# A change to a kernel

A Trainium2 kernel in raw Bass. Each change is traced through the code before it is run; then its result is given, and at the end why.

## The inputs

From the reference program:

~~~python
kernel_name = 'mk_adaln_d1_jaxref_r8_43ea11'
~~~

The reference program's inputs, by name, type and shape:

~~~text
L0_attn_x: float32 [4, 512, 256]
L0_attn_wq: float32 [256, 256]
L0_attn_wk: float32 [256, 64]
L0_attn_wv: float32 [256, 64]
L0_attn_wo: float32 [256, 256]
L0_ffn_gate_w: float32 [16, 256]
L0_ffn_expert_up_w: float32 [16, 352, 256]
L0_ffn_expert_down_w: float32 [16, 256, 176]
L0_ffn_shared_up_w: float32 [704, 256]
L0_ffn_shared_down_w: float32 [256, 352]
L0_c: float32 [4, 256]
L0_wmod: float32 [256, 1536]
~~~

## The kernel

This version passes the check below. Parts that the changes do not touch are left out, as marked.

~~~python
from contextlib import ExitStack
import numpy as np
import concourse.bass as bass
from concourse import mybir
P = 128
ALU = mybir.AluOpType
ACT = mybir.ActivationFunctionType
AX = mybir.AxisListType
F32 = mybir.dt.float32
I32 = mybir.dt.int32
U32 = mybir.dt.uint32
BF16 = mybir.dt.bfloat16
B, T, D = 4, 512, 256
NH, NKV, HD = 32, 8, 8
REP = NH // NKV
DC = D // P
QT = T // P
NT = B * QT
GH = NKV // 2
HH = NH // 2
E, I = 16, 176
G, TOPG, TOPK = 4, 2, 4
# ... lines 23 to 28 stand in the diff
NEG = -1e30
REGION = B * T + P
TILES = B * T * TOPK // P + E - 1
# ... lines 32 to 36 left out
SCALE = float(HD) ** -0.5
SA, CA, GA, SB, CB, GB = (DC * n for n in range(6))
HALVES = 2 * B
GROUPS = [(q, kt) for q in range(QT) for kt in (q, *range(q))]
NG = len(GROUPS)
E_TOT = NG * GH
FIRST = {q: GROUPS.index((q, q)) for q in range(QT)}
S_HEADS = {0: 4, 1: 2, 2: 1, 3: 1}
S_PAIRS = {q: HH // (2 * S_HEADS[q]) for q in range(QT)}
S_BASE = {q: sum(S_PAIRS[k] for k in range(q)) for q in range(QT)}
S_TOT = sum(S_PAIRS.values())
WEIGH = {n: (1, n + 8) if n < 2 else (0, n - 2) for n in range(NG)}
LEAVE = {1: (1, 3), 2: (0, 0), 4: (0, 1), 7: (0, 2)}
# ... lines 50 to 56 stand in the diff
    y_sum = [nc.dram_tensor(f"y_sum{i}", (B * T + P, D), F32, kind="Internal").ap() for i in range(2)]
    y_values = nc.dram_tensor("y_values", (2, GH, REP, HD, T), F32, kind="Internal").ap()
    y_totals = nc.dram_tensor("y_totals", (2, GH * REP, T), F32, kind="Internal").ap()
    y_inverse = nc.dram_tensor("y_inverse", (2, GH * REP, T), F32, kind="Internal").ap()
    with ExitStack() as ctx:
        def sb(name, shape, dt=F32):
            return ctx.enter_context(nc.sbuf_tensor(name, shape, dt))
        def sem(name):
            return ctx.enter_context(nc.semaphore(name))
        bank = ctx.enter_context(nc.psum_tensor("bank", [P, 8, 512], F32))
# ... lines 67 to 69 left out
        earlier = sb("earlier", [P, E, E], BF16)
        before_bf = sb("before_bf", [P, P], BF16)
# ... lines 72 to 77 stand in the diff
        wo_sb = sb("wo_sb", [P, 2, D])
        ln_st = sb("ln_st", [P, QT, 6])
# ... lines 80 to 82 left out
        arena = sb("arena", [P, ARENA])
        def region(start):
            place = [start]
            def take(*dims, dt=F32):
                n = int(np.prod(dims))
                words = n // 2 if dt == BF16 else n
                piece = arena[:, place[0]:place[0] + words]
                place[0] += words
                assert place[0] <= arena.shape[1]
                if dt != F32:
                    piece = piece.bitcast(dt)
                names = "abcd"[:len(dims)]
                return piece.rearrange(f"p ({' '.join(names)}) -> p {' '.join(names)}", **dict(zip(names, dims)))
            return take
        take = region(0)
        probs = take(SLOTS, GH, T)
        Q = [take(HH, T, dt=BF16) for i in range(QBUF)]
        K = [take(GH, T, dt=BF16) for i in (2, 0, 1)]
        K = [K[1], K[2], K[0]]
        take = region(23552)
        ws_up = take(DC, 4 * I)
        ws_down = take(3, D)
        fill = take(ROW)
# ... lines 106 to 112 stand in the diff
        prod = Yp[0].rearrange("p (i d) -> p i d", i=2)
        negm = [sb(f"negm{s}", [P, QT, HH]) for s in range(2)]
        nm_row = sb("nm_row", [HH, P])
        nm_row2 = sb("nm_row2", [HH, P])
        nm_res = sb("nm_res", [HH, P])
        nm_parts = [sb(f"nm_parts{i}", [HH, PARTS, P], BF16) for i in range(2)]
        nm_rows = [nm_row, nm_row2]
        take = region(0)
        wmod_sb = take(DC, 6 * D)
        parts = [region(at_)(3, PARTS, T, dt=BF16) for at_ in (16384, 23552)]
        take = region(26001)
        hT = [take(DC, T) for i in range(2)]
        res = take(3, T)
# ... lines 126 to 130 left out
        take = region(O_AT)
# ... lines 132 to 136 left out
        take = region(0)
        y_back = take(B, 2, QT, D)
        take = region(0)
# ... lines 140 to 142 left out
        take = region(V_AT)
# ... lines 144 to 163 left out
        slots = sb("slots", [P, NT, TOPK], U32)
# ... lines 165 to 169 left out
        tile_row = sb("tile_row", [1, TILES], I32)
        tile_expert = sb("tile_expert", [1, TILES], I32)
# ... lines 172 to 178 stand in the diff
            pos_done pos_used routed run_done table rows_out pad_out cleared tx_done xT_ready up_done silu_done
# ... lines 180 to 186 stand in the diff
        y_out = [sem("y_out0"), sem("y_out1")]
        y_in = [sem("y_in0"), sem("y_in1")]
        t_in = [sem("t_in0"), sem("t_in1")]
        i_out = [sem("i_out0"), sem("i_out1")]
# ... lines 191 to 200 left out
        def above(eng, signal, count):
            if count > 0:
                eng.wait_ge(signal, count)
        def layer_norm(dve, b, to):
# ... lines 205 to 218 left out
            last.then_inc(s["xn_ready"], 1)
        MISC, OBANK = 7, 6
# ... lines 221 to 230 left out
                    misc_use["project", u // 2 - 1, w] = len(misc_use)
# ... lines 232 to 241 stand in the diff
            for t in range(b0 * QT, b1 * QT):
# ... lines 243 to 249 left out
            for t in range(b0 * QT, b1 * QT):
                last = nc.vector.scalar_tensor_tensor(out=rows[:, t, 0:D], in0=X[:, t, :], scalar=norm_mv[:, t, 0:1],
                                                      in1=gate_bc[:, t // QT, 3, :], op0=ALU.subtract, op1=ALU.mult)
            last.then_inc(s["centred"], 1)
        def deviation2(act, b0, b1):
            act.wait_ge(s["norm_mv"], 1 + (b0 > 0))
            nc.scalar.activation(norm_sd[:, b0 * QT:b1 * QT], norm_mv[:, b0 * QT:b1 * QT, 1], ACT.Sqrt,
                                 bias=eps[:, :]).then_inc(s["ln_sdev"], 1)
        def norm_end(dve, b0, b1):
# ... lines 259 to 262 left out
            for t in range(b0 * QT, b1 * QT):
                last = nc.vector.scalar_tensor_tensor(out=rows[:, t, 0:D], in0=rows[:, t, 0:D],
                                                      scalar=norm_rs[:, t:t + 1], in1=gate_bc[:, t // QT, 2, :],
# ... lines 266 to 271 stand in the diff
                          ("tile128", TILES), ("partition", 1)):
# ... lines 273 to 275 left out
        xt_in = [sem(f"xt_in{i}") for i in range(XT)]
        scat = [s["scat0"], s["scat1"]]
        back = [sem(f"y_back{b}") for b in range(B)]
        with nc.Block() as block:
            @block.sync
# ... lines 281 to 299 stand in the diff
                    n = QT * u + q
                    sp.wait_ge(s["nm_split"], 4 * n + 4)
                    for j in range(PARTS):
                        sp.dma_start(Q[u % QBUF][PR + j:PR + j + 1, :, q * P:q * P + P],
                                     nm_parts[q % 2][:, j, :]).then_inc(nm_in[q % 2], 16)
                def send_values(u):
                    h = u % 2
                    sp.wait_ge(s["o_free"], QT * u + QT)
                    above(sp, y_in[h], 32 * (u // 2))
                    for g in range(GH):
                        sp.dma_start(y_values[h, g].rearrange("r d t -> d r t"),
                                     O[h][32 * g:32 * g + HD, :, :]).then_inc(y_out[h], 16)
                        sp.dma_start(y_totals[h, g * REP:g * REP + REP, :].unsqueeze(0),
                                     O[h][32 * g + HD:32 * g + HD + 1, :, :]).then_inc(y_out[h], 16)
                def fetch_values(u):
# ... lines 315 to 319 left out
                    sp.dma_start(totals, y_totals[h].rearrange("n (a t) -> (n a) t", a=P // (GH * REP))).then_inc(t_in[h], 16)
                    sp.dma_start(Yp[0][:, :], y_values[h].rearrange("g r d t -> (g r d) t")).then_inc(y_in[h], 16)
                def spread_inverse(u):
# ... lines 323 to 327 left out
                    sp.dma_start(Yp[1][:, :], y_inverse[h].unsqueeze(1).to_broadcast([GH * REP, HD, T])).then_inc(y_in[h], 16)
# ... lines 329 to 336 left out
                    load_x(b)
# ... lines 338 to 371 stand in the diff
                        send_values(u - 1)
                    if u + 1 < HALVES:
# ... lines 374 to 385 stand in the diff
                        sp.dma_start(y_sum[1].rearrange("(t p) d -> p t d", p=P), zeros).then_inc(s["y_zero"], 16)
                        sp.dma_start(y_sum[0][NT * P:, :], fill[:, 0:D]).then_inc(s["y_zero"], 16)
# ... lines 388 to 393 left out
                sp.dma_start(Yp[1][:, :], y_totals[1].unsqueeze(1).to_broadcast([GH * REP, HD, T])).then_inc(y_in[1], 16)
# ... lines 395 to 410 left out
                sp.wait_ge(s["rows_out"], 16 * NT * TOPK)
# ... lines 412 to 428 left out
            def _(pe):
                def turn_x(b):
                    pe.wait_ge(s["xn_ready"], b + 1)
                    above(pe, s["h_ready"], DC * b)
                    for c in range(DC):
                        for i in range(QT):
                            last = nc.tensor.transpose(bank[:, c, i * P:i * P + P], xn[b % 2][:, i, c * P:c * P + P], ident[:, :])
# ... lines 436 to 453 stand in the diff
                    above(pe, s["misc_free"], b - 1)
                    for i in range(QT):
                        for c in range(DC):
                            last = nc.tensor.matmul(bank[:, 5, i * 64:i * 64 + 64], hT[b % 2][:, c, i * P:i * P + P],
                                                    wv_sb[:, c, :], start=(c == 0), stop=(c == DC - 1),
                                                    skip_group_check=True)
                    last.then_inc(s["qkv_done"], 1)
                def project_in(b):
                    project_k(b)
                    project_q(b, 0)
                    project_q(b, 1)
                    project_v(b)
                def gate_rows():
                    pe.wait_ge(s["wg_in"], 16)
                    for k in range(2):
                        for c in range(DC):
                            last = nc.tensor.matmul(bank[0:B, 6 + k, :], sc_sb[:, c, :],
                                                    wmod_sb[:, c, GA * P + 512 * k:GA * P + 512 * k + 512],
                                                    start=(c == 0), stop=(c == DC - 1))
                    last.then_inc(s["gate_mm"], 1)
                def scores_for_max(u, q, i):
                    b, h, k = u // 2, u % 2, u % QBUF
                    if (q, i) == (0, 0):
                        pe.wait_ge(q_in[k], 48 * (u // QBUF + 1))
                        pe.wait_ge(k_in[k], 48 * (u // QBUF + 1))
                    heads, n = S_HEADS[q], (q + 1) * P
                    pair = S_TOT * u + S_BASE[q] + i
# ... lines 481 to 492 left out
                def scores(u, n, g):
                    k, (q, kt) = u % QBUF, GROUPS[n]
                    if kt == q and g == 0:
                        pe.wait_ge(nm_in[q % 2], 48 * ((QT * u + q) // 2 + 1))
                    tile = E_TOT * u + GH * n + g
                    above(pe, s["st_free"], tile - 1)
                    nc.tensor.matmul(bank[:, 4 + tile % 2, :], K[k][0:KR, g, kt * P:kt * P + P],
                                     Q[k][0:KR, g * REP:g * REP + REP, q * P:q * P + P], start=True, stop=True,
                                     skip_group_check=True).then_inc(s["st_ready"], 1)
                def weigh_values(u, n):
                    b, h, (q, kt) = u // 2, u % 2, GROUPS[n]
                    pe.wait_ge(s["st_free"], E_TOT * u + GH * n + GH)
                    if kt == q:
# ... lines 506 to 512 stand in the diff
                def turn_max(u, q):
                    use = misc_use["turn", u, q]
                    pe.wait_ge(s["s_free"], S_TOT * u + S_BASE[q] + S_PAIRS[q])
                    above(pe, s["misc_free"], use)
                    if u == 0 and q < QT - 1:
                        pe.wait_ge(s["v_done"], q + 2)
                    nc.tensor.transpose(max_place(u, q), negm[u % 2][:, q, :], ident[:, :]).then_inc(s["misc_ready"], 1)
                def project(b, w):
                    use = misc_use["project", b, w]
                    pe.wait_ge(s["y_ready"], 2 * b + 2)
                    above(pe, s["misc_free"], use)
# ... lines 524 to 529 left out
                def half(u):
                    for n, (q, kt) in enumerate(GROUPS):
                        for g in range(GH):
# ... lines 533 to 543 left out
                            elif kt == q and g == 2 and u + 1 < HALVES:
# ... lines 545 to 554 left out
                last.then_inc(s["mod_done"], 1)
# ... lines 556 to 563 stand in the diff
                turn_x(3)
                pe.wait_ge(s["consts"], 1)
                pe.wait_ge(s["h_ready"], DC * B)
                for q in range(QT):
                    for i in range(S_PAIRS[q]):
                        pair = S_BASE[q] + i
                        if pair == 1:
                            pe.wait_ge(s["gate_rows"], 1)
                        scores_for_max(0, q, i)
                        if pair in (2, 13):
                            project_k(2 + pair // 13)
                        elif pair in (4, 15):
                            project_q(2 + pair // 15, 0)
                        elif pair in (6, 17):
                            project_q(2 + pair // 17, 1)
                        elif pair in (8, 19):
                            project_v(2 + pair // 19)
# ... lines 581 to 587 stand in the diff
                    half(u)
                pe.wait_ge(s["s_free"], S_TOT * HALVES)
                def turn(b):
# ... lines 591 to 594 left out
                    for c, k in enumerate((k0, k1)):
# ... lines 596 to 598 left out
                    last.then_inc(s["tr_done"], 1)
# ... lines 600 to 605 left out
                def logits(b):
                    _, k2 = turn_banks(b)
                    pe.wait_ge(s["h_ready"], DC * (B + b) + DC)
# ... lines 609 to 675 left out
                pe.wait_ge(s["ws_up_in"], 16)
                positions(0)
                for m in range(B):
# ... lines 679 to 693 left out
                    if m > 0:
                        pe.wait_ge(s["ws_in"], 48)
# ... lines 696 to 752 left out
            def _(act):
                def deviation(b):
                    act.wait_ge(s["ln_stats"], b + 1)
                    nc.scalar.activation(ln_sd[:, :], ln_mv[:, :, 1], ACT.Sqrt,
# ... lines 757 to 808 stand in the diff
                    act.wait_ge(s["av_done"], cum)
                    if q == 0:
                        above(act, y_out[h], 128 * (u // 2))
                    if (u, q) == (0, 0):
                        act.wait_ge(s["counted"], 1)
                        act.wait_ge(s["gate_out"], 16)
                    nc.scalar.activation(O[h][:, :, q * P:q * P + P],
                                         bank[:, OBANK, :].rearrange("p (r t) -> p r t", r=REP),
                                         ACT.Copy).then_inc(s["o_free"], 1)
                def half(u):
                    for n, (q, kt) in enumerate(GROUPS):
# ... lines 820 to 836 left out
                def out_of_psum_turned(b):
                    act.wait_ge(s["tr_done"], B + b + 1)
                    for c, k in enumerate(turn_banks(b)[0]):
                        nc.scalar.activation(h2T[:, c, b * T:b * T + T], bank[:, k, :], ACT.Copy).then_inc(s["h_ready"], 1)
                out_of_psum_turned(0)
                def logits_out(b):
                    act.wait_ge(s["lg_done"], b + 1)
                    nc.scalar.activation(logit[:, b * QT:b * QT + QT, :],
                                         bank[:, turn_banks(b)[1], 0:QT * E].rearrange("p (i e) -> p i e", i=QT),
                                         ACT.Copy).then_inc(s["lg_ready"], 1)
                def exponential(m):
                    act.wait_ge(s["subtracted"], m + 1)
                    nc.scalar.activation(rt[:, 0], rt[:, 0], ACT.Exp).then_inc(s["exp_l"], 1)
# ... lines 850 to 856 left out
                def store(n):
                    for h in range(2):
# ... lines 859 to 861 left out
                        nc.scalar.activation(y_shared[:, h], bank[:, 7 - h, :].rearrange("p (t d) -> p t d", t=2),
                                             ACT.Copy).then_inc(s["ys_ready"], 1)
# ... lines 864 to 886 left out
                def rows_out_of_psum(t):
                    act.wait_ge(s["tx_done"], t + 1)
                    above(act, s["up_done"], t - 1)
                    nc.scalar.activation(xT[t % 2].rearrange("p c n -> p (c n)"), bank[:, t % 2, 0:DC * P],
                                         ACT.Copy).then_inc(s["xT_ready"], 1)
# ... lines 892 to 895 left out
                def act_out_of_psum(t):
                    act.wait_ge(s["ta_done"], t + 1)
                    above(act, s["dn_done"], t - 1)
                    nc.scalar.activation(actT[t % 2][0:I2].rearrange("p c n -> p (c n)"), bank[0:I2, 4 + t % 2, 0:2 * P],
                                         ACT.Copy).then_inc(s["aT_ready"], 1)
# ... lines 901 to 912 left out
            def _(gp):
                n = [0]
                def step(ins):
                    n[0] += 1
                    ins.then_inc(s["pchain"], 1)
# ... lines 918 to 924 stand in the diff
                def mask(u, n, g):
                    block_ = probs[:, (NG * u + n) % SLOTS, g, :].rearrange("p (r t) -> p r t", r=REP)
                    gp.wait_ge(s["st_free"], E_TOT * u + GH * n + g + 1)
                    nc.gpsimd.affine_select(out=block_, in_=block_, compare_op=ALU.is_ge, fill=0.0, base=0,
                                            pattern=[[0, REP], [1, P]], channel_multiplier=-1).then_inc(s["p_ready"], 1)
                def split(u, q):
                    k = QT * u + q
                    row, to = nm_rows[q % 2], nm_parts[q % 2]
                    gp.wait_ge(s["misc_free"], misc_use["turn", u, q] + 1)
                    above(gp, nm_in[q % 2], 48 * (k // 2))
                    nc.gpsimd.tensor_copy(to[:, 0, :], row[:, :]).then_inc(s["nm_split"], 1)
                    gp.wait_ge(s["nm_split"], 4 * k + 1)
                    nc.gpsimd.tensor_tensor(nm_res[:, :], row[:, :], to[:, 0, :], ALU.subtract).then_inc(s["nm_split"], 1)
                    gp.wait_ge(s["nm_split"], 4 * k + 2)
                    nc.gpsimd.tensor_copy(to[:, 1, :], nm_res[:, :]).then_inc(s["nm_split"], 1)
                    gp.wait_ge(s["nm_split"], 4 * k + 3)
                    nc.gpsimd.tensor_tensor(to[:, 2, :], nm_res[:, :], to[:, 1, :], ALU.subtract).then_inc(s["nm_split"], 1)
                    gp.wait_ge(s["nm_split"], 4 * k + 4)
# ... lines 943 to 945 left out
                gp.wait_ge(s["const_done"], 1)
                for i in range(QBUF):
# ... lines 948 to 961 stand in the diff
                step(nc.gpsimd.affine_select(out=before_bf[:, :], in_=before_bf[:, :], compare_op=ALU.is_gt,
# ... lines 963 to 979 stand in the diff
                        for g in range(GH):
                            mask(u, FIRST[q], g)
                            if g == 2 and q == 0:
# ... lines 983 to 988 stand in the diff
                        gp.wait_ge(s["numbered"], 1)
                        nc.gpsimd.tensor_scalar(fill[:, D:D + 1].bitcast(U32), PLACE["partition"], float(B * T), None,
                                                ALU.add).then_inc(s["filled"], 1)
                        nc.gpsimd.tensor_copy(rows[:, :, D].bitcast(U32), PLACE["token"]).then_inc(s["numbered"], 1)
                        nc.gpsimd.tensor_copy(taken[:, :], PLACE["first"]).then_inc(s["numbered"], 1)
                gp.wait_ge(s["st_ready"], E_TOT * HALVES)
                gp.wait_ge(s["numbered"], 3)
                for m in range(B):
                    gp.wait_ge(s["routed"], m + 1)
                    for i in range(QT):
                        for k in range(TOPK):
                            t = m * QT + i
                            gp.indirect_dma_start(x_rows, bass.IndirectOffsetOnAxis(ap=slots[:, t, k:k + 1], axis=0),
                                                  rows[:, t, :], None).then_inc(s["rows_out"], 16)
                def add_rows(t):
                    gp.wait_ge(s["yo_ready"], t + 1)
                    above(gp, scat[t % 2], 16 * (t // 2))
                    gp.indirect_dma_start(y_sum[t % 2],
                                          bass.IndirectOffsetOnAxis(ap=xt[t % XT][:, D:D + 1].bitcast(U32), axis=0),
                                          yo[t % YO], None, compute_op=ALU.add).then_inc(scat[t % 2], 16)
                gp.wait_ge(s["y_zero"], 32)
                for h in range(2):
                    gp.wait_ge(ys_out[h], 16 * B)
# ... lines 1012 to 1014 left out
            def _(dve):
                def norm(b):
# ... lines 1017 to 1028 stand in the diff
                    for k, g_ps in enumerate(gates):
                        nc.vector.tensor_scalar(row_sgn[0:B, k, :], g_ps, 0.0, 2.0, ALU.is_ge, ALU.mult)
                        last = nc.vector.tensor_scalar(row_abs[0:B, k, :], g_ps, -1.0, 0.25, ALU.mult, ALU.max)
                    link(dve, last)
                    for k, g_ps in enumerate(gates):
                        last = nc.vector.tensor_tensor(row_abs[0:B, k, :], g_ps, row_abs[0:B, k, :], ALU.max)
                    nc.vector.tensor_copy(row_mod[0:B, 2, :], bank[0:B, 6, D:2 * D])
                    link(dve, nc.vector.tensor_scalar(row_mod[0:B, 3, :], bank[0:B, 7, 0:D], 1.0, None, ALU.add))
                    nc.vector.scalar_tensor_tensor(out=row_mod[0:B, 0:2, :], in0=row_sgn[0:B], scalar=-1.0,
                                                   in1=row_abs[0:B], op0=ALU.add,
                                                   op1=ALU.mult).then_inc(s["gate_rows"], 1)
                def maxima(u, q, i):
                    heads, n = S_HEADS[q], (q + 1) * P
                    pair = S_TOT * u + S_BASE[q] + i
                    buf = first_bank(u, pair)
                    dve.wait_ge(s["s_ready"], pair + 1)
# ... lines 1045 to 1047 left out
                def take_max(u, q):
# ... lines 1049 to 1051 left out
                    nc.vector.tensor_copy(nm_rows[q % 2][:, :], max_place(u, q)).then_inc(s["misc_free"], 1)
# ... lines 1053 to 1058 left out
                def residual(b, w):
                    use = misc_use["project", b, w]
                    if (b, w) == (0, 0):
                        dve.wait_ge(s["gate_bc"], 16)
# ... lines 1063 to 1070 left out
                def half(u):
                    for n, (q, kt) in enumerate(GROUPS):
                        for g in range(GH):
# ... lines 1074 to 1079 left out
                            elif kt == q and g == 2 and u + 1 < HALVES:
# ... lines 1081 to 1086 left out
                                residual(u // 2 - 1, g // 2)
                            if u == HALVES - 1 and (n, g) == (1, 0):
# ... lines 1089 to 1094 stand in the diff
                nc.vector.tensor_copy(mod[:, SA:SA + DC, :], mod_ps[:, SA:SA + DC, :]).then_inc(s["mod_used"], 1)
# ... lines 1096 to 1105 stand in the diff
                        pair = S_BASE[q] + i
                        maxima(0, q, i)
                        if pair in (9, 20):
                            residue(2 + pair // 20)
# ... lines 1110 to 1123 left out
                def before(v, k, to):
                    mine = v[:, :, 0:k].unsqueeze(3).to_broadcast([P, QT, k, k])
# ... lines 1126 to 1134 left out
                def begin(m):
# ... lines 1136 to 1138 left out
                    nc.vector.tensor_tensor(expd, lg, over(mx, E), ALU.subtract).then_inc(s["subtracted"], 1)
# ... lines 1140 to 1198 left out
                    step(nc.vector.tensor_tensor(n, taken[:, :], PLACE["first"], ALU.subtract))
# ... lines 1200 to 1297 left out
~~~

## The check

Each version is built for the chip and then run in the instruction-level simulator with its race detector on. The run must end, and the outputs must be finite and agree with the reference within bounds. A version can fail by a data race, a semaphore race, a deadlock, NaN or inf, wrong values, a read of memory that it has not written, or a refusal by the build. The simulator fills memory that was never written with NaN and refuses most reads of bytes that still belong to an earlier tile.

## Change 1, to the kernel above

~~~diff
--- before.py
+++ after.py
@@ -23,6 +23,8 @@
 I1 = I - P
 SCHUNKS = (P, P, 2 * I - 2 * P)
 PARTS = 3
+VW = HD + 1
+TP = T + 64
 PR = PARTS * PARTS * HD
 KR = PR + PARTS
 EPS = 1e-5
@@ -50,7 +52,7 @@
 SLOTS = 4
 QBUF = 3
 def adaln_block(nc, x, wq, wk, wv, wo, gate_t, up_t, down_t, shared_up_t, shared_down_t, c_t, wmod, out):
-    q_parts = nc.dram_tensor("q_parts", (B, 2, PARTS, HD, HH * T), BF16, kind="Internal").ap()
+    q_parts = nc.dram_tensor("q_parts", (B, 2, PARTS, HD, HH, TP), BF16, kind="Internal").ap()
     k_parts = nc.dram_tensor("k_parts", (B, PARTS, 2, HD, GH * T), BF16, kind="Internal").ap()
     mod_rows = nc.dram_tensor("mod_rows", (B, 4 * D), F32, kind="Internal").ap()
     x_rows = nc.dram_tensor("x_rows", (DUMMY + P, ROW), F32, kind="Internal").ap()
@@ -72,6 +74,7 @@
         ones_bf = sb("ones_bf", [P, P], BF16)
         counts = sb("counts", [P, 3 * E + TOPK + 2 * TILES + 1])
         eps = sb("eps", [P, 1])
+        warm = sb("warm", [P, 1])
         X = sb("X", [P, NT, D])
         gate_bc = sb("gate_bc", [P, B, 4, D])
         mod = sb("mod", [P, 2 * DC, B])
@@ -106,7 +109,7 @@
         rows = take(NT, ROW)
         V_AT, O_AT = 30369, 34465
         take = region(V_AT)
-        V = take(NT, NKV, 32)
+        V = take(NT, NKV, VW)
         O = [take(REP, T) for s in range(2)]
         Yp = [take(T) for k in range(2)]
         Y = [take(T) for s in range(2)]
@@ -172,7 +175,7 @@
         tab = sb("tab", [1, 3, TILES])
         names = """norm2 y_mm added norm_st norm_mv centred inverse_sd w_in wm_in wg_in c_in wo_in
             const_done silu_c mod_done mod_used gate_mm gate_rows gate_out gate_bc v_ones k_ones ln_stats ln_sdev xn_ready
-            tr_done h_ready qkv_done qkv_high v_done res1 mid_done low_done consts counted
+            tr_done h_ready qkv_done qkv_high v_done res1 mid_done low_done low_first first_out warmed consts counted
             s_ready s_free st_ready st_free av_done o_free misc_ready misc_free nm_split y_ready x2_ready
             lg_done lg_ready soft exp_l route chain pchain inverted p_ready numbered gate_in ws_up_in wu_in wd_in wd_zero
             ws_in filled sh_up sh_silu sh_a sh_down ys_ready ys_out0 ys_out1 y_zero subtracted sel_ready
@@ -180,7 +183,7 @@
             a_ready ta_done aT_ready dn_done yo_ready extra scat0 scat1 fin out_done""".split()
         s = {n: sem(n) for n in names}
         x_in = [sem(f"x_in{b}") for b in range(B)]
-        q_out = [sem(f"q_out{i}") for i in range(2)]
+        q_out = [sem(f"q_out{b}") for b in range(B)]
         q_in = [sem(f"q_in{i}") for i in range(QBUF)]
         k_in = [sem(f"k_in{i}") for i in range(QBUF)]
         nm_in = [sem("nm_in_even"), sem("nm_in_odd")]
@@ -232,10 +235,6 @@
         def pairs_after(q, slot):
             n = (q + 1) * GH
             return range(slot * S_PAIRS[q] // n, (slot + 1) * S_PAIRS[q] // n)
-        def first_bank(u, pair):
-            return (6 if u == 0 else 2) * (pair % 2)
-        def max_place(u, q):
-            return bank[0:HH, 5, 2 * P:3 * P] if u == 0 and q < QT - 1 else bank[0:HH, MISC, 0:P]
         def turn_banks(b):
             return ((0, 1), 2) if b == 0 else ((3, 4), 5) if b == 1 else ((7, 6), 7)
         def norm_start(dve, b0, b1):
@@ -266,6 +265,16 @@
                                                       op0=ALU.mult, op1=ALU.add)
                 if t % QT == QT - 1:
                     last.then_inc(s["norm2"], 1)
+        def first_bank(u, pair):
+            return (6 if u == 0 else 2) * (pair % 2)
+        def max_place(u, q):
+            return bank[0:HH, 5, 2 * P:3 * P] if u == 0 and q < QT - 1 else bank[0:HH, MISC, 0:P]
+        def products_of(b):
+            return 4 + 3 * b
+        def parts_of(b):
+            return 3 + 2 * b
+        def residues_of(b):
+            return 3 + b
         PLACE = {}
         at_ = 0
         for name, num in (("first", E), ("k128", E), ("token", NT), ("slot", TOPK), ("tile", TILES),
@@ -281,19 +290,23 @@
             def _(sp):
                 def load_x(b):
                     sp.dma_start(X[:, b * QT:b * QT + QT, :], x[b].rearrange("(t p) d -> p t d", p=P)).then_inc(x_in[b], 16)
+                def store_keys(b, signal):
+                    sp.dma_start(k_parts[b].rearrange("j h d (g t) -> (h d g) j t", g=GH),
+                                 parts[b % 2][0:64, 2, :, :]).then_inc(signal, 16)
+                def store_side(b, h, signal):
+                    sp.dma_start(q_parts[b, h].rearrange("j d n t -> (d n) j t")[:, :, 0:T],
+                                 parts[b % 2][:, h, :, :]).then_inc(signal, 16)
                 def store_parts(b):
-                    i = b % 2
-                    sp.wait_ge(s["low_done"], b + 1)
-                    sp.dma_start(q_parts[b].rearrange("h j d (n t) -> (d n) (h j) t", n=HH),
-                                 parts[i][:, 0:2, :, :].rearrange("p h j t -> p (h j) t")).then_inc(q_out[i], 16)
-                    sp.dma_start(k_parts[b].rearrange("j h d (g t) -> (h d g) j t", g=GH),
-                                 parts[i][0:64, 2, :, :]).then_inc(q_out[i], 16)
+                    sp.wait_ge(s["low_done"], b)
+                    sp.dma_start(q_parts[b].rearrange("h j d n t -> (d n) (h j) t")[:, :, 0:T],
+                                 parts[b % 2][:, 0:2, :, :].rearrange("p h j t -> p (h j) t")).then_inc(q_out[b], 16)
+                    store_keys(b, q_out[b])
                 def load_half(u):
                     b, h, i = u // 2, u % 2, u % QBUF
                     for n in range(PARTS):
                         rows_ = slice(PARTS * HD * n, PARTS * HD * n + PARTS * HD)
-                        sp.dma_start(Q[i][rows_, :, :].rearrange("p n t -> p (n t)"),
-                                     q_parts[b, h].rearrange("j d m -> (j d) m")).then_inc(q_in[i], 16)
+                        sp.dma_start(Q[i][rows_, :, :],
+                                     q_parts[b, h].rearrange("j d n t -> (j d) n t")[:, :, 0:T]).then_inc(q_in[i], 16)
                         sp.dma_start(K[i][rows_, :, :].rearrange("p g t -> p (g t)"),
                                      k_parts[b, n, h].unsqueeze(0).to_broadcast([PARTS, HD, GH * T])).then_inc(k_in[i], 16)
                 def put_negm(u, q):
@@ -338,34 +351,27 @@
                 sp.dma_start(wmod_sb[:, :, GA * P:], wm[:, :, GA * P:]).then_inc(s["wg_in"], 16)
                 sp.dma_start(wo_sb[:, :, :], wo.rearrange("(s p) n -> p s n", p=P)).then_inc(s["wo_in"], 16)
                 sp.dma_start(gate_sb[:, :, :], gate_t.rearrange("(c p) e -> p c e", p=P)).then_inc(s["gate_in"], 16)
-                store_parts(0)
-                sp.wait_ge(q_out[0], 32)
+                sp.wait_ge(s["low_first"], 1)
+                store_keys(0, s["first_out"])
+                sp.wait_ge(s["low_first"], 2)
+                store_side(0, 0, s["first_out"])
+                sp.wait_ge(s["low_first"], 3)
+                store_side(0, 1, q_out[0])
+                sp.wait_ge(s["first_out"], 32)
                 sp.wait_ge(s["k_ones"], QBUF)
                 load_half(0)
+                sp.wait_ge(q_out[0], 16)
                 load_half(1)
-                store_parts(1)
                 sp.wait_ge(s["gate_rows"], 1)
                 sp.dma_start(mod_rows, row_mod[0:B, :, :].rearrange("p m d -> p (m d)")).then_inc(s["gate_out"], 16)
+                store_parts(1)
                 put_negm(0, 0)
                 store_parts(2)
                 put_negm(0, 1)
-                store_parts(3)
                 put_negm(0, 2)
-                sp.wait_ge(s["gate_out"], 16)
-                sp.dma_start(gate_bc[:, :, :, :].rearrange("p b m d -> p (b m d)"),
-                             mod_rows.rearrange("b m -> (b m)").unsqueeze(0).to_broadcast([P, B * 4 * D])
-                             ).then_inc(s["gate_bc"], 16)
-                for i in range(2):
-                    sp.wait_ge(q_out[i], 64)
-                load_half(2)
-                sp.dma_start(ws_up, shared_up_t.rearrange("(c p) n -> p c n", p=P)).then_inc(s["ws_up_in"], 16)
-                for k, w in enumerate(SCHUNKS):
-                    sp.dma_start(ws_down[0:w, k, :], shared_down_t[k * P:k * P + w, :]).then_inc(s["ws_in"], 16)
                 for u in range(HALVES):
                     if u > 0 and u + 2 < HALVES:
                         sp.wait_ge(s["st_ready"], E_TOT * u)
-                        if (u + 2) % 2 == 0:
-                            sp.wait_ge(q_out[(u // 2 + 1) % 2], 32 * ((u // 2 + 1) // 2 + 1))
                         load_half(u + 2)
                     put_negm(u, QT - 1)
                     if u > 0:
@@ -374,12 +380,27 @@
                         put_negm(u + 1, 0)
                     if u > 0:
                         fetch_values(u - 1)
+                    else:
+                        sp.wait_ge(q_out[1], 32)
+                        sp.wait_ge(q_out[2], 32)
+                        load_half(2)
+                        store_parts(3)
                     if u + 1 < HALVES:
                         put_negm(u + 1, 1)
+                    if u == 0:
+                        sp.wait_ge(s["gate_out"], 16)
+                        sp.dma_start(gate_bc[:, :, :, :].rearrange("p b m d -> p (b m d)"),
+                                     mod_rows.rearrange("b m -> (b m)").unsqueeze(0).to_broadcast([P, B * 4 * D])
+                                     ).then_inc(s["gate_bc"], 16)
                     if u > 0:
                         spread_inverse(u - 1)
                     if u + 1 < HALVES:
                         put_negm(u + 1, 2)
+                    if u == 0:
+                        sp.wait_ge(q_out[3], 32)
+                        sp.dma_start(ws_up, shared_up_t.rearrange("(c p) n -> p c n", p=P)).then_inc(s["ws_up_in"], 16)
+                        for k, w in enumerate(SCHUNKS):
+                            sp.dma_start(ws_down[0:w, k, :], shared_down_t[k * P:k * P + w, :]).then_inc(s["ws_in"], 16)
                     if u == 1:
                         sp.wait_ge(s["filled"], 1)
                         zeros = fill[:, 0:D].unsqueeze(1).to_broadcast([P, NT + 1, D])
@@ -436,18 +457,18 @@
                     last.then_inc(s["tr_done"], 1)
                 def project_k(b):
                     pe.wait_ge(s["h_ready"], DC * b + DC)
-                    above(pe, s["res1"], b)
+                    above(pe, s["res1"], residues_of(b - 1) if b else 0)
                     for c in range(DC):
                         last = nc.tensor.matmul(bank[0:64, 4, :], wk_sb[:, c, :], hT[b % 2][:, c, :],
                                                 start=(c == 0), stop=(c == DC - 1))
                     last.then_inc(s["qkv_done"], 1)
                 def project_q(b, m):
                     if m == 0:
-                        above(pe, s["res1"], b)
+                        above(pe, s["res1"], residues_of(b - 1) if b else 0)
                     for c in range(DC):
                         last = nc.tensor.matmul(bank[:, 2 + m, :], wq_sb[:, c, m * P:m * P + P], hT[b % 2][:, c, :],
                                                 start=(c == 0), stop=(c == DC - 1))
-                    if m == 1:
+                    if m == 1 or b == 0:
                         last.then_inc(s["qkv_done"], 1)
                 def project_v(b):
                     above(pe, s["v_done"], b)
@@ -506,7 +527,7 @@
                         pe.wait_ge(s["p_ready"], GH * (QT * u + q) + GH)
                         above(pe, s["o_free"], QT * u + q)
                     for g in range(GH):
-                        last = nc.tensor.matmul(bank[32 * g:32 * g + 32, OBANK, :], V[:, b * QT + kt, h * GH + g, :],
+                        last = nc.tensor.matmul(bank[32 * g:32 * g + VW, OBANK, :], V[:, b * QT + kt, h * GH + g, :],
                                                 probs[:, (NG * u + n) % SLOTS, g, :], start=(kt == q),
                                                 stop=(kt == max(q - 1, 0)), skip_group_check=True)
                     last.then_inc(s["av_done"], 1)
@@ -556,8 +577,11 @@
                 pe.wait_ge(s["const_done"], 1)
                 turn_x(0)
                 pe.wait_ge(s["w_in"], 48)
-                project_in(0)
+                project_k(0)
+                project_q(0, 0)
+                project_q(0, 1)
                 turn_x(1)
+                project_v(0)
                 gate_rows()
                 project_in(1)
                 turn_x(2)
@@ -581,7 +605,7 @@
                     if q > 0:
                         turn_max(0, q - 1)
                 pe.wait_ge(s["wo_in"], 16)
-                pe.wait_ge(s["res1"], B)
+                pe.wait_ge(s["res1"], residues_of(B - 1))
                 pe.wait_ge(s["v_done"], B)
                 pe.wait_ge(s["misc_free"], QT - 1)
                 for u in range(HALVES):
@@ -757,52 +781,64 @@
                                          bias=eps[:, :]).then_inc(s["ln_sdev"], 1)
                 def modulate(b):
                     act.wait_ge(s["tr_done"], b + 1)
-                    above(act, s["qkv_done"], 3 * (b - 1))
+                    above(act, s["qkv_done"], products_of(b - 2) if b >= 2 else 0)
                     for c in range(DC):
                         nc.scalar.activation(hT[b % 2][:, c, :], bank[:, c, :], ACT.Identity,
                                              bias=mod[:, SA + c, b:b + 1],
                                              scale=mod[:, CA + c, b:b + 1]).then_inc(s["h_ready"], 1)
                 act.wait_ge(s["c_in"], 16)
                 nc.scalar.activation(sc_sb, c_sb, ACT.Silu).then_inc(s["silu_c"], 1)
-                def copies_high(b):
-                    mine = parts[b % 2]
-                    act.wait_ge(s["qkv_done"], 3 * b + 1)
+                def high_keys(b):
+                    act.wait_ge(s["qkv_done"], products_of(b - 1) + 1 if b else 1)
                     if b >= 2:
-                        act.wait_ge(q_out[b % 2], 32 * (b // 2))
-                    nc.scalar.activation(mine[0:64, 2, 0, :], bank[0:64, 4, :], ACT.Copy).then_inc(s["qkv_high"], 1)
-                    act.wait_ge(s["qkv_done"], 3 * b + 2)
-                    nc.scalar.activation(mine[:, 0:2, 0, :], bank[:, 2:4, :], ACT.Copy).then_inc(s["qkv_high"], 1)
-                def copies_mid(b):
-                    mine = parts[b % 2]
-                    act.wait_ge(s["res1"], b + 1)
-                    nc.scalar.activation(mine[:, 0:2, 1, :], res[:, 0:2, :], ACT.Copy).then_inc(s["mid_done"], 1)
-                    nc.scalar.activation(mine[0:64, 2, 1, :], res[0:64, 2, :], ACT.Copy).then_inc(s["mid_done"], 1)
+                        act.wait_ge(q_out[b - 2], 32 if b > 2 else 16)
+                    if b == 2:
+                        act.wait_ge(s["first_out"], 32)
+                    nc.scalar.activation(parts[b % 2][0:64, 2, 0, :], bank[0:64, 4, :],
+                                         ACT.Copy).then_inc(s["qkv_high"], 1)
+                def high_sides(b, h0, h1):
+                    act.wait_ge(s["qkv_done"], products_of(b - 1) + 2 if b else 2 + h0)
+                    nc.scalar.activation(parts[b % 2][:, h0:h1, 0, :], bank[:, 2 + h0:2 + h1, :],
+                                         ACT.Copy).then_inc(s["qkv_high"], 1)
+                def mid_keys(b):
+                    act.wait_ge(s["res1"], residues_of(b) if b else 1)
+                    nc.scalar.activation(parts[b % 2][0:64, 2, 1, :], res[0:64, 2, :], ACT.Copy).then_inc(s["mid_done"], 1)
+                def mid_sides(b, h0, h1):
+                    act.wait_ge(s["res1"], residues_of(b) if b else 2 + h0)
+                    nc.scalar.activation(parts[b % 2][:, h0:h1, 1, :], res[:, h0:h1, :], ACT.Copy).then_inc(s["mid_done"], 1)
                 def values(b):
-                    act.wait_ge(s["qkv_done"], 3 * b + 3)
+                    act.wait_ge(s["qkv_done"], products_of(b))
                     if b == 0:
                         act.wait_ge(s["v_ones"], 1)
                     nc.scalar.activation(V[:, b * QT:b * QT + QT, :, 0:HD],
                                          bank[:, 5, 0:QT * 64].rearrange("p (t g d) -> p t g d", t=QT, g=NKV),
                                          ACT.Copy).then_inc(s["v_done"], 1)
+                def later_parts(b):
+                    high_keys(b)
+                    high_sides(b, 0, 2)
+                    mid_keys(b)
+                    mid_sides(b, 0, 2)
+                    values(b)
                 deviation(0)
                 act.wait_ge(s["mod_used"], 2)
                 modulate(0)
                 deviation(1)
-                copies_high(0)
-                copies_mid(0)
+                high_keys(0)
+                high_sides(0, 0, 1)
+                mid_keys(0)
+                mid_sides(0, 0, 1)
+                high_sides(0, 1, 2)
+                modulate(1)
+                mid_sides(0, 1, 2)
                 values(0)
-                modulate(1)
                 deviation(2)
                 deviation(3)
-                copies_high(1)
-                copies_mid(1)
-                values(1)
+                nc.scalar.activation(warm[:, :], eps[:, :], ACT.Exp).then_inc(s["warmed"], 1)
+                later_parts(1)
                 modulate(2)
                 modulate(3)
                 for b in range(2, B):
-                    copies_high(b)
-                    copies_mid(b)
-                    values(b)
+                    later_parts(b)
                 def out_of_psum(u, q):
                     h = u % 2
                     cum = NG * u + FIRST[q] + q + 1
@@ -918,7 +954,7 @@
                     gp.wait_ge(s["pchain"], n[0])
                 def low(b):
                     mid, low_ = parts[b % 2][:, :, 1, :], parts[b % 2][:, :, 2, :]
-                    gp.wait_ge(s["mid_done"], 2 * b + 2)
+                    gp.wait_ge(s["mid_done"], parts_of(b))
                     nc.gpsimd.tensor_tensor(low_[:, 0:2], res[:, 0:2, :], mid[:, 0:2], ALU.subtract)
                     nc.gpsimd.tensor_tensor(low_[0:64, 2], res[0:64, 2, :], mid[0:64, 2],
                                             ALU.subtract).then_inc(s["low_done"], 1)
@@ -948,14 +984,11 @@
                     above(gp, s["k_ones"], i)
                     nc.gpsimd.memset(K[i][64:96, :, :], 1.0).then_inc(s["k_ones"], 1)
                 gp.wait_ge(s["k_ones"], QBUF)
-                gp.wait_ge(s["xn_ready"], 1)
-                nc.gpsimd.memset(V, 1.0).then_inc(s["v_ones"], 1)
                 step(nc.gpsimd.tensor_copy(ident_bf[:, :], ident[:, :]))
                 step(nc.gpsimd.memset(mask_qk[:, :, :], 0.0))
                 nc.gpsimd.affine_select(out=mask_qk[:, :, :], in_=mask_qk[:, :, :], compare_op=ALU.is_ge,
                                         fill=NEG, base=0, pattern=[[0, REP], [-1, P]],
                                         channel_multiplier=1).then_inc(s["consts"], 1)
-                low(0)
                 step(nc.gpsimd.memset(before_bf[:, :], 1.0))
                 step(nc.gpsimd.memset(ones_bf[:, :], 1.0))
                 step(nc.gpsimd.memset(earlier[:, :, :], 1.0))
@@ -963,17 +996,16 @@
                                              fill=0.0, base=0, pattern=[[1, P]], channel_multiplier=-1))
                 step(nc.gpsimd.affine_select(out=earlier[:, :, :], in_=earlier[:, :, :], compare_op=ALU.is_gt,
                                              fill=0.0, base=0, pattern=[[1, E], [-1, E]], channel_multiplier=0))
-                low(1)
                 at_ = 0
                 for step_, num, cm in ((REGION, E, 0), (P, E, 0), (P, NT, 1), (1, TOPK, 0), (1, TILES, 0),
                                        (P, TILES, 0), (0, 1, 1)):
                     step(nc.gpsimd.iota(counts_i[:, at_:at_ + num], [[step_, num]], 0, cm))
                     at_ += num
                 nc.gpsimd.tensor_copy(counts[:, :], counts_i[:, :]).then_inc(s["counted"], 1)
+                low(1)
                 split(0, 0)
                 low(2)
                 split(0, 1)
-                low(3)
                 split(0, 2)
                 for u in range(HALVES):
                     for q in range(QT):
@@ -983,6 +1015,8 @@
                                 split(u, QT - 1)
                             elif g == 2 and u + 1 < HALVES:
                                 split(u + 1, q - 1)
+                        if (u, q) == (0, 0):
+                            low(3)
                     if u == 0:
                         gp.wait_ge(s["counted"], 1)
                         nc.gpsimd.memset(fill[:, :], 0.0).then_inc(s["numbered"], 1)
@@ -1017,12 +1051,25 @@
                     dve.wait_ge(x_in[b], 16)
                     layer_norm(dve, b, lambda i: xn[b % 2][:, i, :])
                 def residue(b):
-                    dve.wait_ge(s["qkv_high"], 2 * b + 2)
-                    above(dve, s["low_done"], b)
+                    dve.wait_ge(s["qkv_high"], parts_of(b))
+                    dve.wait_ge(*((s["low_done"], b - 1) if b > 1 else (s["low_first"], 3)))
                     mine = parts[b % 2]
                     nc.vector.tensor_tensor(res[:, 0:2, :], bank[:, 2:4, :], mine[:, 0:2, 0, :], ALU.subtract)
                     nc.vector.tensor_tensor(res[0:64, 2, :], bank[0:64, 4, :], mine[0:64, 2, 0, :],
                                             ALU.subtract).then_inc(s["res1"], 1)
+                def first(piece):
+                    return (0, 64, 2, 4) if piece == 0 else (0, P, piece - 1, piece + 1)
+                def first_residue(piece):
+                    a, z, c, k = first(piece)
+                    dve.wait_ge(s["qkv_high"], piece + 1)
+                    nc.vector.tensor_tensor(res[a:z, c, :], bank[a:z, k, :], parts[0][a:z, c, 0, :],
+                                            ALU.subtract).then_inc(s["res1"], 1)
+                def first_low(piece):
+                    a, z, c, k = first(piece)
+                    dve.wait_ge(s["mid_done"], piece + 1)
+                    dve.wait_ge(s["res1"], piece + 1)
+                    nc.vector.tensor_tensor(parts[0][a:z, c, 2, :], res[a:z, c, :], parts[0][a:z, c, 1, :],
+                                            ALU.subtract).then_inc(s["low_first"], 1)
                 def gate_rows():
                     dve.wait_ge(s["gate_mm"], 1)
                     gates = (bank[0:B, 6, 0:D], bank[0:B, 7, D:2 * D])
@@ -1089,6 +1136,7 @@
                                 dve.wait_ge(s["x2_ready"], 2 * (B - 1))
                                 norm_start(dve, 0, B - 1)
                 link(dve, nc.vector.memset(eps[:, :], EPS))
+                nc.vector.memset(V, 1.0).then_inc(s["v_ones"], 1)
                 norm(0)
                 dve.wait_ge(s["mod_done"], 1)
                 mod_ps = bank[:, 7, 0:2 * DC * B].rearrange("p (m b) -> p m b", b=B)
@@ -1096,10 +1144,15 @@
                 nc.vector.tensor_scalar(mod[:, CA:CA + DC, :], mod_ps[:, CA:CA + DC, :], 1.0, None,
                                         ALU.add).then_inc(s["mod_used"], 1)
                 norm(1)
-                residue(0)
+                first_residue(0)
+                first_residue(1)
+                first_low(0)
+                first_low(1)
+                first_residue(2)
+                first_low(2)
                 norm(2)
+                gate_rows()
                 norm(3)
-                gate_rows()
                 residue(1)
                 for q in range(QT):
                     for i in range(S_PAIRS[q]):
~~~

### Trace

**1. Hunks in order.**
- Constants: VW = 9, TP = 576.
- q_parts gains padded rows of TP.
- New sb `warm`.
- V shrinks to [P, NT, NKV, 9], so O, Yp and Y move down.
- New semaphores low_first, first_out, warmed; q_out becomes one per batch.
- first_bank and max_place move; products_of, parts_of and residues_of are new.
- SP: store_keys, store_side, new store_parts; store_parts(3), load_half(2), gate_bc, ws_up and ws_down move into u == 0.
- PE: thresholds; project_v(0) after turn_x(1); value matmul writes 9 partitions per group of bank 6.
- ACT: batch 0 in pieces, and an Exp warm-up.
- Pool: V memset and low(0) go; low(1) moves; low(3) goes after q = 0 of u = 0.
- DVE: V memset, first_residue, first_low, gate_rows before norm(3).

**2. Counts.** Batch 0 raises qkv_done four times (k, q0, q1, v), later batches three: 4, 7, 10, 13, which is products_of. qkv_high: 3, 5, 7, 9, and mid_done the same, which is parts_of. res1: 3, 4, 5, 6, which is residues_of. low_done now starts at batch 1, so `sp.wait_ge(s["low_done"], b)` is exact, and residue(b) waits for b − 1. The thresholds agree.

**3. Does the start-up deadlock?** ACT issues modulate(1) before mid_sides(0,1,2). It needs tr_done 2, from turn_x(1), which needs xn_ready 2 from norm(1), ahead of first_residue on DVE. ACT has already issued deviation(1). values(0) needs qkv_done 4, and project_v(0) follows turn_x(1). DVE's gate_rows needs gate_mm, issued right after project_v(0); ACT's deviation(3) then gets its statistics. project_in(1) needs res1 3, from DVE before norm(2). residue(2) at pair 9 needs low_done 1, and Pool's low(1) precedes split(0,0). residue(3) at pair 20 (in q = 3) needs low_done 2, and low(2) needs only split(0,0) and residue(2). No cycle.

**4. Batch 0 pieces.** first_low(piece) waits for mid_done and its own res1, so the read of res is ordered even on one engine. The Trainium skill's Vector engine page warns that the per-instruction DRAIN does not make a same-engine read-after-write safe; here the semaphore does. residue(1) waits for low_first 3 before overwriting res. Banks: ACT and DVE read bank 4, then 2, then 3, each DVE read after the matching qkv_high. high_keys(2) waits for q_out[0] 16 and first_out 32, so parts[0] is reused only after all three stores.

**5. Are bank 6 rows 9 to 31 of each quadrant unwritten?** ACT still copies `bank[:, OBANK, :]` whole. With u = 0, odd pairs use first_bank = 6; pair 1 of q = 0 has 4 heads × 128 = 512 columns over 128 query rows. Those rows are finite score data, and av_done follows on the same PE stream. send_values reads only rows 32g to 32g + 8; column 8 of V stays 1.0, giving the totals. Stale rows never leave O.

**6. Addresses.** V is 16·8·9 = 1152 words: 30369 to 31521. O runs to 35617, Yp to 36641, Y to 37665. `O_AT` stays 34465, so O[0] now misses that region and O[1] meets its start; the first O write still waits for counted and gate_out. What lies in lines 132 to 136 is left out. The V memset sits on DVE before norm(0); values(0) waits for v_ones.

**7. Padded q_parts.** `(d n)` merges because d strides HH·TP and n strides TP; `(h j)` and `(j d)` merge likewise. Writes and reads both stop at T, so padding bytes are never read. Q[i][rows_] is 24 × 16 × 512 on both sides.

**8. Loads of Q and K.** Q[2] is words 16384 to 20480, over parts[0] (16384 to 18688). load_half(2) waits for q_out[2] 32, so the batch 2 stores are complete. Batch 1 data is covered by q_out[1] 32, and batch 3 by q_out[3] 32 before load_half(6).

**9. What shares bytes with parts[1]?** parts[1] starts at 23552 and takes 3·3·512/2 = 2304 words, ending at 25856. From 23552, ws_up takes 2·704 = 1408 words to 24960, ws_down 3·256 = 768 to 25728, and fill starts at 25728. Thus fill covers the last 128 words of parts[1]: index [2, 2, 256:512], the low part of the keys. store_keys(3) reads exactly that on partitions 0 to 63, through `parts[b % 2][0:64, 2, :, :]`. The ws_up load is guarded by `sp.wait_ge(q_out[3], 32)`. Is the fill memset guarded?

**10. Pool's route to the memset.** Before the change, SP waited for both q_out at 64 before put_negm(0,3). Its nm_in gated scores(0, n=6), whose st_free gated mask(0, 6, g), and Pool passed that before `nc.gpsimd.memset(fill[:, :], 0.0)`. That removed wait was the guard.
Afterwards SP issues put_negm(0,3), put_negm(1,0), load_half(2), store_parts(3), put_negm(1,1), gate_bc, put_negm(1,2), then waits for q_out[3]. Pool runs low(3) after q = 0, the masks of q = 1, 2, 3, and splits k = 4, 5, 6, then waits for counted (long satisfied) and memsets fill.

**11. Does another wait carry the store's completion?** Masks of n = 6 need nm_in[1] 96, that is k = 1 and 3, issued before store_parts(3). Split k = 5 needs nm_in[1] 96. Split k = 6 needs nm_in[0] 144: k = 0, 2, 4, and put_negm(1,0) also precedes the store. Their misc_free counts come from turns of half 1 scores, which need only load_half(1). ACT waits only for q_out[0] and q_out[1]. The sole printed wait for q_out[3] is on SP, after every one of these. A later DMA on the same queue need not help: the skill's DMA page says completion is not FIFO per issuing engine. The memset of fill and the DMA read of parts[1] are therefore unordered.

**12. Remaining places.** rows (26001 up) covers hT and res; low(3) is followed on Pool by splits that wait for their own nm_split counts, and PE's projections are behind the scores. `warm` is private, and warmed has no waiter. gate_bc has its own buffer, and residual waits for it.

**13. Weighing.** Counts, start-up order, partial V rows and padding hold. One hazard remains: Pool zeroing fill while store_keys(3) may still read those bytes. In time the store may often finish first, but no semaphore orders it, so the race detector is expected to report it. The forecast is a data race.

Verdict before the run: it fails with a data race (chance of passing: 17 in 100).

### Result

The version failed with a data race.

~~~text
RaceCondition: Single-core race (core 0)
WRITE(arena) without proper synchronization with prior op READ(arena) that updates q_out3 to 32, but this WRITE only waited on q_out3 >= 0. The prior op is SDMA packets on HWDGE queue of SP (qSPDynamicHW) engines 0,1,2,3,4,5,6,7,8,9,10,11,12,13,14,15 (#54 on engine 0).
Prior Instruction I-123 :  SP DMACopy out=[dt.bfloat16@k_parts_set+294912:[[512, 64], [32768, 3], [1, 512]]] in=[dt.bfloat16@arena_set+50176:[[81218, 64], [512, 3], [1, 512]]] queue=qSPDynamicHW mode=Copy oob_is_err=True cce_op=AluOpType.bypass single_packet=False ant_dge_precooked=False  update:S[q_out3]+=16
Current Instruction I-10285 :  PL Memset wait:S[counted]>=1 out=[dt.float32@arena_set+25728:[[40609, 128], [1, 273]]] mode=Const constant=0  update:S[numbered]++1
~~~

## Trying a fix

Steps 9 to 11 found it: I-10285 is Pool's fill memset at word 25728, I-123 is store_keys(3) reading parts[1], and `q_out3 >= 0` is the missing wait. Pool must wait for both batch 3 stores, 32, directly before the memset; SP's order stays untouched.

~~~diff
--- before.py
+++ after.py
@@ -1020,4 +1020,5 @@
                     if u == 0:
                         gp.wait_ge(s["counted"], 1)
+                        gp.wait_ge(q_out[3], 32)
                         nc.gpsimd.memset(fill[:, :], 0.0).then_inc(s["numbered"], 1)
                         gp.wait_ge(s["numbered"], 1)
~~~

Both stores of batch 3 add 16 to q_out[3], so 32 means that the reads of parts[1] are over. SP reaches them with low_done 3 and the splits for half 1 that Pool has already issued, so the wait closes no cycle, and nothing raises q_out[3] later. The remaining risk is a fault in the second half of the kernel that this race hid, most likely around the moved O, Yp and Y, whose neighbours are partly left out. Chance of passing: 84 in 100.

The patched version failed with a data race.

~~~text
RaceCondition: Single-core race (core 0)
WRITE(arena) without proper synchronization with prior op READ(arena) which is DVE instruction #398, but this WRITE is only synchronized with DVE instructions through #397.
Prior Instruction I-12109 : DVE TensorTensor wait:S[y_in1]>=128 out=[dt.float32@arena_set+37153:[[40609, 128], [1, 512]]] in=[dt.float32@arena_set+35617:[[40609, 128], [1, 512]], dt.float32@arena_set+36129:[[40609, 128], [1, 512]]] op=AluOpType.mult  update:S[y_ready]++1
Current Instruction I-12115 : DVE TensorTensor wait:S[sh_silu]>=3 out=[dt.float32@arena_set+35489:[[40609, 96], [1, 512]]] in=[dt.float32@bank_set+2560:[[4096, 96], [1, 512]], dt.float32@arena_set+32673:[[40609, 96], [1, 512]]] op=AluOpType.mult  update:S[sh_a]++1
~~~

### A second try, on top of the first

The run shows the fill race gone; a race that it hid now stands. DVE #398 (I-12109) reads Yp[0] at 35617 and Yp[1] at 36129 into Y[1] at 37153; I-12115 writes 512 words from 35489, up to 36001, over Yp[0] with no wait on #398. 35489 is O_AT, 34465, plus 1024, so the target is likely in the fixed `region(O_AT)`. `V = take(NT, NKV, VW)` set it off: V fell from 4096 to 1152 words, so O, Yp and Y slid down 2944, and Yp[0] from 38561 to 35617. A repair can keep Yp and Y clear of that region's early words. Starting O at O_AT restores all three at once, Y[1] ending at 40609; a wait would need a left-out line.

~~~diff
--- before.py
+++ after.py
@@ -111,4 +111,5 @@
         take = region(V_AT)
         V = take(NT, NKV, VW)
+        take = region(O_AT)
         O = [take(REP, T) for s in range(2)]
         Yp = [take(T) for k in range(2)]
~~~

O, Yp and Y return to 34465, 38561 and 39585, the addresses under which the tail passed, and V stays inside its old bytes with rows of nine. The space ends at 40609, the arena's width. The new risk is O[0] over start-up buffers of the left-out lines, since the start-up order changed; its first write still waits for av_done, counted and gate_out, which cover the projections, the iotas and row_mod. Chance of passing: 86 in 100.

The patched version passed the check.

The passing run confirms the wait and the layout together; the wait alone had ended the `fill` race. It was not run on a chip. Both faults are cured. Pool's memset can no longer overlap the last stores, and the slide of `O`, `Yp` and `Y` is given up, which leaves 2944 words between `V` and `O` unused in that region. The second try guessed, marked as likely, that the overwriting tile belongs to `region(O_AT)`. The line that makes the overwriting tile is among those left out, so the second repair rests on the addresses in the message.

## Why change 1 failed

The deciding rule is the one on the Trainium skill's DMA page: only the full semaphore increment proves that a transfer is complete. In the passing kernel SP waited for both `q_out[i]` at 64 before `put_negm(0, QT - 1)`, and that reached Pool through `nm_in`, `scores`, `st_free` and the masks. A chip has this hazard too: a late read could send zeros into `k_parts`. Whether timing ever exposes it was not run.

The second fault has a rule of its own. Bytes may be overwritten only after their last reader has finished, and between two compute instructions on DVE program order does not prove that to the check. The write waits for `sh_silu` at 3, which the last multiply of the attention values does not raise. With the wide `V`, `Yp` lay above `O`, from 38561, so the 512 words at 35489 fell wholly inside `O[0]`. The distance was the protection there, not a semaphore between these two instructions.

The trace in hindsight. The forecast was right. Steps 9 to 11 decided it: the 128-word overlap, the lost `nm_in` chain, and the `nm_in` thresholds 96, 96 and 144, all met by transfers issued before `store_parts(3)`.

Step 3 is false in "`low(2)` needs only split(0,0) and residue(2)": the code waits for `mid_done` at `parts_of(2)` = 7, raised by ACT's mid copies. Its no-deadlock conclusion is unharmed.

Step 6 recounts the addresses correctly but weighs only the first `O` write against the region at `O_AT`. It does not ask who writes over `Yp` and `Y` at their new places near the end. Step 13's "One hazard remains" is therefore false: the run with the first race mended showed a second, and the patched version passed once `O` began at `O_AT` again.

To carry over. When a store and its completion wait are moved later on one queue, list the engines that relied on that wait indirectly, and check every later tenant of the store's source bytes, including one that overlaps only its tail. When one piece of a packed region shrinks, do the same for every piece that slides down behind it.
